# Four stacked cross-attention layers over masked context, in token groups

A Trainium2 kernel in raw Bass, and a series of changes to it. Each change is traced through the code, then its result is given.

The kernel runs four cross-attention layers, `L0` to `L3`, over 64 batches, in eight groups of eight; seven groups run in a `Fori` loop and the last is peeled. Of five engine streams, the PE, Scalar and Vector ones follow shared step lists: `PROLOGUE` prepares weights and the first group's operands, and `ORDER` runs one group while its front steps prepare the next. Each `P` step is one PE fill of a `proj` PSUM bank, which raises `proj_full`; the Scalar or Vector engine copies it out and raises `proj_free`. `p_count` turns a step's place in the list into a bank and a running count, with `P_BASE` as the count the prologue leaves behind. `scores`, `turned` and `weighted` are further two-bank rings, Sync loads the groups and stores `result`, and Pool builds the mixing matrices, spreads the keys and, inside the loop, normalises the next group.

## The inputs

The reference program's inputs, by name, type and shape:

~~~text
x: float32 [64, 64, 256]
ctx_2048: float32 [64, 64, 256]
mask_BxS2_bf1: bool [64, 64]
L0_xattn_Wn: float32 [64, 64]
L0_xattn_bn: float32 [64]
L0_xattn_Wm: float32 [64, 64]
L0_xattn_bm: float32 [64]
L0_xattn_Wl: float32 [64, 64]
L0_xattn_bl: float32 [64]
L0_xattn_Wo: float32 [64, 64]
L0_xattn_bo: float32 [64]
L1_xattn_Wq: float32 [256, 256]
L1_xattn_Wk: float32 [256, 256]
L1_xattn_Wv: float32 [256, 256]
L1_xattn_Wo: float32 [256, 256]
L1_xattn_ln_gamma: float32 [256]
L1_xattn_ln_beta: float32 [256]
L1_xattn_gate: float32 [1]
L2_xattn_Wq: float32 [256, 256]
L2_xattn_Wk: float32 [256, 256]
L2_xattn_Wv: float32 [256, 256]
L2_xattn_Wo: float32 [256, 256]
L2_xattn_ln_gamma: float32 [256]
L2_xattn_ln_beta: float32 [256]
L2_xattn_gate: float32 [1]
L3_xattn_w_q: float32 [256, 256]
L3_xattn_w_k: float32 [256, 256]
L3_xattn_w_v: float32 [256, 256]
L3_xattn_w_o: float32 [256, 256]
L3_xattn_alpha: float32 []
~~~

## The kernel

This version passes the check below. Parts that the changes do not touch are left out, as marked.

~~~python
from contextlib import ExitStack
import concourse.bass as bass
from concourse import mybir
F32 = mybir.dt.float32
F32R = mybir.dt.float32r
U8 = mybir.dt.uint8
ALU = mybir.AluOpType
ACT = mybir.ActivationFunctionType
AX_X = mybir.AxisListType.X
P = 128
B, C, D = 64, 64, 256
NH, HD = 16, 16
GB = 8
NG = B // GB
NP = GB // 2
TOK = GB * C
HALF = TOK // 2
NK = D // P
NJ = NH // 2
EPS = 1e-5
VW = HD * 2 + 1
V0W = C + 1
def group_order(front):
    def p(name, i):
        return [("P", name, i)]
    def at(kind, l, *i):
        return [(kind, l, n) for n in i]
    def S(l, i):
        return at("S", l, i)
    def X(l, i):
        return at("X", l, i)
    def T(l, i):
        return at("T", l, i)
    def A(l, i):
        return at("A", l, i)
    def nxt(step):
        return [step] if front else []
    f = front_order() if front else [[]] * 12
    f = [[s] if s else [] for s in f]
    o = [("SC", 0)]
    o += S(0, 0) + S(0, 1) + X(0, 0) + p("K1", 0) + T(0, 0)
    for b in range(2, GB):
        o += S(0, b) + X(0, b - 1) + A(0, b - 2) + T(0, b - 1)
        o += {3: p("K1", 1), 6: p("Q1", 0), 7: X(0, 7) + p("V1", 0)}.get(b, [])
        o += nxt(("ST", b // 2 - 1)) if b % 2 else []
    o += S(1, 0) + A(0, 6) + T(0, 7) + S(1, 1) + X(1, 0) + p("V1", 1) + A(0, 7) + nxt(("ST", 3)) + nxt(("MV", 0))
    o += S(1, 2) + X(1, 1) + p("K2", 0) + S(1, 3) + p("Q1", 1) + T(1, 0) + X(1, 2) + p("K2", 1)
    o += A(1, 0) + S(1, 4) + X(1, 3) + S(1, 5) + T(1, 1) + X(1, 4)
    o += S(1, 6) + A(1, 1) + X(1, 5) + S(1, 7) + T(1, 2) + X(1, 6) + p("V2", 0) + p("AT1", 0)
    o += A(1, 2) + X(1, 7) + p("O1", 0) + T(1, 3) + p("V2", 1) + p("Q2", 0)
    o += A(1, 3) + S(2, 0) + S(2, 1) + X(2, 0) + p("AT1", 1) + p("K3", 0)
    o += S(2, 2) + X(2, 1) + p("O1", 1) + S(2, 3) + T(2, 0) + X(2, 2) + p("K3", 1) + p("Q2", 1)
    o += A(2, 0) + S(2, 4) + X(2, 3) + S(2, 5) + T(2, 1) + X(2, 4)
    o += S(2, 6) + A(2, 1) + X(2, 5) + S(2, 7) + T(2, 2) + X(2, 6) + p("V3", 0) + p("AT2", 0)
    o += A(2, 2) + X(2, 7) + p("O2", 0) + T(2, 3) + p("V3", 1)
    o += A(2, 3) + S(3, 0) + p("AT2", 1) + f[0] + f[1] + p("O2", 1) + X(3, 0) + f[2] + f[3]
    o += S(3, 1) + T(3, 0) + p("XN", 0) + X(3, 1) + f[4] + f[5] + p("XN", 1) + T(3, 1) + p("PV", 0) + f[6] + f[7]
    return o + p("PV", 1) + f[8] + f[9] + f[10] + f[11]
def front_order():
    return [("P", n, i) for n in ("xT", "cT", "nT", "Mn", "Mm", "V0") for i in range(2)]
def prologue_order():
    def p(*names):
        return [("P", n, 0) for n in names]
    f = front_order()
    o = p("W0T") + f[0:2] + [("ST", n) for n in range(NP)] + [("MV", 0)] + p("MS") + f[2:4] + [("NM", 0), ("TG", 0)]
    o += p("Wq1", "Wk1", "Wv1") + f[4:8] + p("Wq2", "Wk2", "Wv2") + [("KB", 1)] + p("Wo3T", "M3", "Wo1", "VW3", "W0")
    o += [("KB", 2)] + p("VB1", "Wo2", "VB2")
    return o + f[8:]
def build(nc, x, ctx_in, mask, w, cst, out):
    ORDER = group_order(True)
    LAST_ORDER = group_order(False)
    PROLOGUE = prologue_order()
    FRONT = front_order()
    SPLIT_WEIGHTS = [s for s in PROLOGUE if s[0] == "P" and s not in FRONT and (s[1][0] == "W" and s[1][1] in "qkv" or s[1] in ("Wo1", "Wo2", "M3", "VW3"))]
    def numbered(order, kind):
        n, at = 0, {}
        for s in order:
            if kind == "A" and s[0] == "A" and s[1] == 0:
                at[s] = n
                n += s[2] % 2
            elif s[0] == kind:
                per = {"T": {1: 2, 2: 2}, "A": {1: 2, 2: 2}}.get(kind, {}).get(s[1], 1)
                at[s] = n
                n += per
        return at, n
    p_at, p_n = numbered(ORDER, "P")
    p_at_last, _ = numbered(LAST_ORDER, "P")
    p_at_pro, p_n_pro = numbered(PROLOGUE, "P")
    s_at, s_n = numbered(ORDER, "S")
    t_at, t_n = numbered(ORDER, "T")
    a_at, a_n = numbered(ORDER, "A")
    assert p_n % 2 == 0 and p_n_pro % 2 == 0 and s_n % 2 == 0 and t_n % 2 == 0 and a_n % 2 == 0
    P_BASE = p_n_pro // 2
    def p_count(g, step, last):
        if g is None:
            n = p_at_pro[step]
            return n % 2, n // 2 + 1
        n = (p_at_last if last else p_at)[step]
        return n % 2, g * (p_n // 2) + (P_BASE + n // 2 + 1)
    def ring_count(g, n, total):
        fills = g * (total // 2) + (n // 2 + 1)
        return n % 2, fills, g * (total // 2) + (n // 2 + 2)
    with ExitStack() as stack:
        def sb(name, shape, dt=F32):
            return stack.enter_context(nc.sbuf_tensor(name, shape, dt))
        def pair_of(name, shape):
            return sb(name + "_hi", shape, F32R), sb(name + "_lo", shape, F32R)
        def sem(name):
            return stack.enter_context(nc.semaphore(name))
        def bank(name):
            return stack.enter_context(nc.psum_tensor(name, [P, 512], F32))
        const = sb("const", [P, 2 * P + 6])
# ... lines 113 to 120 left out
        work = sb("work", [P, 12, NK * D])
        raw = {n: work[:, i, :].rearrange("o (k h) -> o k h", k=NK)
               for i, n in enumerate(("q1", "k1", "v1", "o1", "q2", "k2", "v2", "o2", "q3", "k3", "v3", "o3"))}
        wT = {n: pair_of(f"wT_{n}", [P, NK, D]) for n in ("q1", "k1", "v1", "o1", "q2", "k2", "v2", "o2", "k3", "v3")}
# ... lines 125 to 167 left out
        probs = work[:, 0:4, :]
        probsT = work[:, 4:8, :]
        recip = sb("recip", [P, 2, 8])
        x_scaled = sb("x_scaled", [P, 2, 2, C])
        attn = xT[:].rearrange("t k n -> t (k n)").rearrange("t (p h j d) -> t p h j d", p=NP, h=2, j=NJ)
        attnT = pair_of("attnT", [P, 2, HALF])
        k3T = sb("k3T", [P, NK, TOK])
        v3 = sb("v3", [P, NP, D])
        sums3 = sb("sums3", [P, 2, 2])
        recip3 = sb("recip3", [P, 2, 2])
        probs3 = sb("probs3", [P, NP, 2, C])
        result = sb("result", [P, NP, D])
        v_bias_wide = result[:, 2:4, :].rearrange("p l (m c) -> p l m c", m=NK)
        bias_product = shifted[:, :, D:2 * D]
        bl_wide, bo_row = result[:, 0, 0:P], result[:, 1, 0:C]
        proj = [bank("proj0"), bank("proj1")]
        scores = [bank("scores0"), bank("scores1")]
        turned = [bank("turned0"), bank("turned1")]
        weighted = [bank("weighted0"), bank("weighted1")]
        proj_full, proj_free = [sem(f"proj_full{i}") for i in range(2)], [sem(f"proj_free{i}") for i in range(2)]
        scores_full, scores_free = [sem(f"scores_full{i}") for i in range(2)], [sem(f"scores_free{i}") for i in range(2)]
        turned_full, turned_free = [sem(f"turned_full{i}") for i in range(2)], [sem(f"turned_free{i}") for i in range(2)]
        weighted_full, weighted_free = [sem(f"weighted_full{i}") for i in range(2)], [sem(f"weighted_free{i}") for i in range(2)]
        b0_loaded = sem("b0_loaded")
        w0_loaded, w3_loaded, w1_loaded, w2_loaded = sem("w0_loaded"), sem("w3_loaded"), sem("w1_loaded"), sem("w2_loaded")
        const_loaded, mask_loaded, scales_loaded = sem("const_loaded"), sem("mask_loaded"), sem("scales_loaded")
        group_loaded = sem("group_loaded")
        cleared, w0_ready = sem("cleared"), sem("w0_ready")
        mask_ready, mix_col_ready, mask_sum_ready = sem("mask_ready"), sem("mix_col_ready"), sem("mask_sum_ready")
        tanh_ready, bl_ready = sem("tanh_ready"), sem("bl_ready")
        pool_held, sp_held, dve_held, act_held = sem("pool_held"), sem("sp_held"), sem("dve_held"), sem("act_held")
        sum_columns_ready = sem("sum_columns_ready")
        w_hi, o_sorted_ready = sem("w_hi"), sem("o_sorted_ready")
        stats_ready, mv_ready = sem("stats_ready"), sem("mv_ready")
        ve_ready, rstd_ready, normed = sem("ve_ready"), sem("rstd_ready"), sem("normed")
        mix_step, mix_ready = sem("mix_step"), sem("mix_ready")
        half_ready = sem("half_ready")
        ctx_hi, k_spread, kv_ready = sem("ctx_hi"), sem("k_spread"), sem("kv_ready")
        bias_step, o_bias_ready = sem("bias_step"), sem("o_bias_ready")
        rowmax, exps, recip_ready, state_sum, state_hi, state_split = sem("rowmax"), sem("exps"), sem("recip_ready"), sem("state_sum"), sem("state_hi"), sem("state_split")
        attn_hi, sums_ready, probs3_ready, stored = sem("attn_hi"), sem("sums_ready"), sem("probs3_ready"), sem("stored")
        result_free = sem("result_free")
        x_g = x.rearrange("(g p h) c d -> g (h c) p d", p=NP, h=2)
        c_g = ctx_in.rearrange("(g p h) c d -> g (h c) p d", p=NP, h=2)
        y_g = out.rearrange("(g q p h) c d -> g q (h c) p d", q=2, p=2, h=2)
        m_g = mask.rearrange("(g k) s -> g (k s)", k=GB)
        blk = stack.enter_context(nc.Block())
        def w_in(m):
            return m.rearrange("(k p) h -> p k h", p=P)
        @blk.sync
        def _(sp):
            def hold(signal, n):
                sp.wait_ge(signal, n)
                sp.sem_inc(sp_held, 1)
            def load_group(g):
                sp.dma_start(mrow_u8[:].rearrange("r p k -> r (p k)"),
                             m_g[g].unsqueeze(0).broadcast_to([P, TOK])).then_inc(group_loaded, 16)
                sp.dma_start(x_raw[:], x_g[g]).then_inc(group_loaded, 16)
                sp.dma_start(c_raw[:], c_g[g]).then_inc(group_loaded, 16)
            def iteration(g, last):
                if not last:
                    for i in range(2):
                        hold(proj_full[i], g * (p_n // 2) + P_BASE)
                    hold(normed, g + 1)
                    hold(mix_ready, g + 1)
                    load_group(g + 1)
                for q in range(2):
                    i, n = p_count(g, ("P", "PV", q), last)
                    hold(proj_free[i], n)
                    sp.dma_start(y_g[g, q], result[:, 2 * q:2 * q + 2, :]).then_inc(stored, 16)
                sp.wait_ge(stored, 32 * g + 32)
                sp.sem_inc(result_free, 1)
            sp.dma_start(const[:], cst).then_inc(const_loaded, 16)
            sp.dma_start(mask_u8[:], mask.rearrange("(p h) s -> p (h s)", h=2)).then_inc(mask_loaded, 16)
            load_group(0)
            for n in "qkvo":
                sp.dma_start(raw[n + "1"][:], w_in(w[f"L1_xattn_W{n}"])).then_inc(w1_loaded, 16)
            for l in (1, 2):
                for k in range(NK):
                    sp.dma_start(gamma[:, l - 1, k:k + 1], w[f"L{l}_xattn_ln_gamma"][P * k:P * k + P].unsqueeze(1)).then_inc(scales_loaded, 16)
                sp.dma_start(beta_row[:, l - 1, :], w[f"L{l}_xattn_ln_beta"].unsqueeze(0).broadcast_to([P, D])).then_inc(scales_loaded, 16)
                sp.dma_start(gates[:, l - 1:l], w[f"L{l}_xattn_gate"].unsqueeze(0).broadcast_to([P, 1])).then_inc(scales_loaded, 16)
            sp.dma_start(gates[:, 2:3], w["L3_xattn_alpha"].unsqueeze(0).broadcast_to([P, 1])).then_inc(scales_loaded, 16)
            for n in "qkvo":
                sp.dma_start(raw[n + "2"][:], w_in(w[f"L2_xattn_W{n}"])).then_inc(w2_loaded, 16)
            for i, n in enumerate(("bn", "bm", "bl")):
                sp.dma_start(w0_cols[:, i:i + 1], w[f"L0_xattn_{n}"].unsqueeze(1).unsqueeze(0).broadcast_to([2, C, 1])).then_inc(b0_loaded, 16)
            sp.dma_start(bo_row, w["L0_xattn_bo"].unsqueeze(0).broadcast_to([P, C])).then_inc(b0_loaded, 16)
            sp.sem_inc(result_free, 1)
            with sp.Fori(0, NG - 1) as g:
                iteration(g, False)
            iteration(NG - 1, True)
        @blk.tensor
        def _(pe):
            def split_product(o, lhs, rhs, first, last):
                (lh, ll), (rh, rl) = lhs, rhs
                pe.matmul(o, lh, rh, start=first, stop=False)
                pe.matmul(o, lh, rl, start=False, stop=False)
                return pe.matmul(o, ll, rh, start=False, stop=last)
            def cut(hl, *index):
                return hl[0][index], hl[1][index]
            ALL = slice(None)
            def features_by_tokens(o, wname, m, operand):
                for k in range(NK):
                    mm_ = split_product(o, cut(wT[wname], ALL, k, slice(P * m, P * m + P)), cut(operand, ALL, k, ALL),
                                        k == 0, k == NK - 1)
                return mm_
            def half_group(o, wname, operand):
                for m in range(NK):
                    mm_ = features_by_tokens(o[:, HALF * m:HALF * m + HALF], wname, m, operand)
                return mm_
            def tokens_by_features(o, operand, wname, p):
                for k in range(NK):
                    mm_ = split_product(o, cut(operand, ALL, k, slice(P * p, P * p + P)), cut(wT[wname], ALL, k, ALL),
                                        k == 0, k == NK - 1)
                return mm_
            def wait_copied(g, last, steps, filling=None):
                base = 0 if g is None else g * (p_n // 2)
                need = {}
                for step in steps:
                    bk, n = p_count(None if g is None else 0, step, last)
                    need[bk] = max(need.get(bk, 0), n)
                if filling:
                    bk, n = p_count(None if g is None else 0, filling, last)
                    need[bk] = max(need.get(bk, 0), n - 1)
                for bk, n in need.items():
                    if n:
                        pe.wait_ge(proj_free[bk], base + n)
            def proj_step(g, step, last):
                _, name, i = step
                bk, n = p_count(g, step, last)
                o = proj[bk]
                wait_copied(g, last, [("P", "AT" + name[1], i)] if name in ("O1", "O2") else [], filling=step)
                if name == "xT":
                    if i == 0 and g is None:
                        pe.wait_ge(group_loaded, 48)
                    elif i == 0:
                        pe.wait_ge(group_loaded, g * 48 + 96)
                    for p in range(NP):
                        mm_ = pe.transpose(o[:, P * p:P * p + P], x_raw[:, p, P * i:P * i + P], ident)
                elif name == "cT":
                    for p in range(NP):
                        mm_ = pe.transpose(o[:, P * p:P * p + P], c_raw[:, p, P * i:P * i + P], ident)
                elif name == "nT":
                    if i == 0:
                        pe.wait_ge(normed, 1 if g is None else g + 2)
                        pe.wait_ge(mix_ready, 1 if g is None else g + 2)
                    for p in range(NP):
                        mm_ = pe.matmul(o[:, P * p:P * p + P], c_norm[:, p, P * i:P * i + P], mix[:, p, :],
                                        start=True, stop=True)
                elif name in ("Mn", "Mm"):
                    src, wi = (x_norm, 0) if name == "Mn" else (c_norm, 1)
                    for q in range(2):
                        mm_ = pe.matmul(o[:, D * q:D * q + D], w0T[:, wi, :], src[:, 2 * i + q, :], start=True, stop=True)
                elif name == "V0":
                    for q in range(2):
                        for s in range(2):
# ... lines 325 to 337 left out
                elif name in ("AT1", "AT2"):
                    for q in range(2):
                        p = 2 * i + q
                        for c in range(2):
                            ba, _, na = ring_count(g, a_at[("A", int(name[2]), p)] + c, a_n)
                            pe.wait_ge(weighted_free[ba], na)
                        for h in range(2):
                            mm_ = pe.transpose(o[:, (2 * q + h) * P:(2 * q + h + 1) * P],
                                               attn[:, p, h].rearrange("t j d -> t (j d)"), ident)
                elif name in ("O1", "O2"):
                    mm_ = half_group(o, f"o{name[1]}", attnT)
                elif name == "XN":
                    for q in range(2):
                        p = 2 * i + q
                        for k in range(NK):
                            mm_ = pe.transpose(o[:, D * q + P * k:D * q + P * k + P], state[:, k, P * p:P * p + P], ident)
                elif name == "PV":
                    bt, _, nt = ring_count(g, t_at[("T", 3, i)], t_n)
                    pe.wait_ge(turned_free[bt], nt)
                    for q in range(2):
                        p = 2 * i + q
                        mm_ = pe.matmul(o[:, D * q:D * q + D], probsT[:, i, P * q:P * q + P], v3[:, p, :], start=True, stop=True)
                mm_.then_inc(proj_full[bk], 1)
            def weight_step(step):
                name = step[1]
                bk, n = p_count(None, step, False)
                o = proj[bk]
                wait_copied(None, False, {"W0": [("P", "W0T", 0)], "VW3": [("P", "Wo3T", 0)]}.get(name, []), filling=step)
                if name == "W0T":
                    pe.wait_ge(const_loaded, 16)
                    pe.wait_ge(w0_ready, 2)
                    pe.wait_ge(mask_ready, 1)
                    for i in range(3):
                        pe.transpose(o[:, P * i:P * i + P], w0_bd[:, i, :], ident)
                    mm_ = pe.transpose(o[:, 3 * P:3 * P + B // 2], mask_f[:], ident[0:B // 2, 0:B // 2])
                elif name == "W0":
                    pe.wait_ge(bl_ready, 1)
                    pe.matmul(o[:, 0:P], bl_wide, w0T[:, 2, :], start=True, stop=True)
                    mm_ = pe.matmul(o[:, P:2 * P], w0_bd[:, 3, :], w0T[:, 2, :], start=True, stop=True)
                elif name == "MS":
                    mm_ = pe.matmul(o[:, 0:B // 2], block, mask_col[:], start=True, stop=True)
                elif name == "Wo3T":
                    pe.wait_ge(w3_loaded, 64)
                    for k in range(NK):
                        for m in range(NK):
                            mm_ = pe.transpose(o[:, D * k + P * m:D * k + P * m + P], raw["o3"][:, m, P * k:P * k + P], ident)
                elif name == "M3":
                    for k in range(NK):
                        for m in range(NK):
                            mm_ = pe.matmul(o[:, D * k:D * k + D], raw["k3"][:, m, P * k:P * k + P], raw["q3"][:, m, :],
                                            start=m == 0, stop=m == NK - 1)
                elif name == "VW3":
                    for k in range(NK):
                        for m in range(NK):
                            mm_ = pe.matmul(o[:, D * k:D * k + D], raw["v3"][:, m, P * k:P * k + P], wo3T[:, m, :],
                                            start=m == 0, stop=m == NK - 1)
                elif name in ("VB1", "VB2"):
                    l = int(name[2])
                    pe.wait_ge(bias_step, 2 * l)
                    for m in range(NK):
                        mm_ = pe.transpose(o[:, P * m:P * m + P], v_bias_wide[:, l - 1, m, :], ident)
                else:
                    which, l = name[1], name[2]
                    if which == "q":
                        pe.wait_ge(w1_loaded if l == "1" else w2_loaded, 64)
                    src = raw[which + l] if which != "o" else o_sorted[int(l) - 1]
                    if which == "o":
                        pe.wait_ge(o_sorted_ready, int(l))
                    for k in range(NK):
                        for m in range(NK):
                            mm_ = pe.transpose(o[:, D * k + P * m:D * k + P * m + P], src[:, m, P * k:P * k + P], ident)
                mm_.then_inc(proj_full[bk], 1)
            def scores_step(g, step, last):
                _, l, i = step
# ... lines 412 to 414 left out
                if l == 0:
                    if i == 0:
                        for r in range(2):
                            pe.wait_ge(proj_free[r], g * (p_n // 2) + (P_BASE - 1))
                    h = C * (i % 2)
                    for u in range(2):
# ... lines 421 to 430 left out
                else:
                    wait_copied(g, last, [("P", "O2", i), ("P", "K3", 0), ("P", "K3", 1)])
                    for q in range(2):
                        p = 2 * i + q
# ... lines 435 to 462 left out
            def weighted_step(g, step, last):
                _, l, i = step
                for c in range(2 if l in (1, 2) else 1):
# ... lines 466 to 472 left out
                    if l == 0:
                        if i == 0:
                            for r in range(2):
                                pe.wait_ge(proj_free[r], g * (p_n // 2) + P_BASE)
                        for u in range(2):
                            for s in range(2):
# ... lines 479 to 481 left out
                    else:
                        if l == 1 and i == 0 and c == 0:
                            pe.wait_ge(sum_columns_ready, g + 1)
                        if i % 2 == 0 and c == 0:
                            wait_copied(g, last, [("P", f"V{l}", i // 2)])
                        e = probsT[:, 2 * (i % 2) + c, :].rearrange("k (j t) -> k j t", t=P)
# ... lines 488 to 492 left out
            def iteration(g, last):
                for step in (LAST_ORDER if last else ORDER):
                    if step[0] == "P":
                        proj_step(g, step, last)
                    elif step[0] == "S":
                        scores_step(g, step, last)
                    elif step[0] == "T":
                        turn_step(g, step)
                    elif step[0] == "A":
                        weighted_step(g, step, last)
            for free in scores_free + turned_free + weighted_free:
                pe.sem_inc(free, 1)
            for step in PROLOGUE:
                if step in FRONT:
                    proj_step(None, step, False)
                elif step[0] == "P":
                    weight_step(step)
            pe.wait_ge(cleared, 1)
            with pe.Fori(0, NG - 1) as g:
                iteration(g, False)
            iteration(NG - 1, True)
        @blk.scalar
        def _(act):
            def full(g, step, last):
                bk, n = p_count(g, step, last)
                act.wait_ge(proj_full[bk], n)
                return proj[bk], proj_free[bk]
            def proj_step(g, step, last):
                _, name, i = step
                if name == "xT":
                    o, free = full(g, step, last)
                    act.activation(xT[:, i, :], o[:], ACT.Copy).then_inc(free, 1)
                elif name in ("cT", "nT"):
                    o, _ = full(g, step, last)
                    act.activation((cT if name == "cT" else nT)[0][:, i, :], o[:], ACT.Copy).then_inc(ctx_hi, 1)
                elif name in ("Mn", "Mm"):
                    o, free = full(g, step, last)
                    if g is None:
                        act.wait_ge(b0_loaded, 64)
                    dst, col = (mn, 0) if name == "Mn" else (mm, 1)
                    act.activation(dst[:, 2 * i:2 * i + 2, :], o[:].rearrange("c (q t) -> c q t", q=2), ACT.Identity,
                                   bias=w0_cols[:, col:col + 1]).then_inc(free, 1)
# ... lines 535 to 587 left out
            def turn_step(g, step):
                _, l, i = step
                for c in range(2 if l in (1, 2) else 1):
# ... lines 591 to 593 left out
                    width = 512 if l < 3 else D
                    act.activation(probsT[:, slot, 0:width], turned[bk][:, 0:width], ACT.Copy).then_inc(turned_free[bk], 1)
            def weight_step(step):
                name = step[1]
                if name in ("W0T", "W0", "MS", "VB1", "VB2"):
                    return
                o, free = full(None, step, False)
                v = o[:].rearrange("h (k m) -> h k m", k=NK)
                if name == "Wo3T":
                    act.activation(wo3T, v, ACT.Identity, scale=gates[:, 2:3]).then_inc(free, 1)
                elif name == "M3":
                    act.activation(wT["k3"][0][:], v, ACT.Copy, scale=D ** -0.5).then_inc(w_hi, 1)
                elif name == "VW3":
                    act.activation(wT["v3"][0][:], v, ACT.Copy).then_inc(w_hi, 1)
                else:
                    which, l = name[1], int(name[2])
                    if which == "o":
                        act.activation(wT[which + name[2]][0][:], v, ACT.Identity, scale=tgates[:, l - 1:l]).then_inc(w_hi, 1)
                    elif which == "q":
                        act.activation(wT[which + name[2]][0][:], v, ACT.Copy).then_inc(w_hi, 1)
                    else:
                        for k in range(NK):
                            ins = act.activation(wT[which + name[2]][0][:, k, :], v[:, k, :], ACT.Identity,
                                                 scale=gamma[:, l - 1, k:k + 1])
                        ins.then_inc(w_hi, 1)
            def iteration(g, last):
                for step in (LAST_ORDER if last else ORDER):
                    if step[0] == "P":
                        proj_step(g, step, last)
                    elif step[0] == "X":
                        exp_step(g, step)
                    elif step[0] == "T":
                        turn_step(g, step)
# ... lines 627 to 641 left out
        def _(dve):
            def full(g, step, last):
                bk, n = p_count(g, step, last)
                dve.wait_ge(proj_full[bk], n)
                return proj[bk], proj_free[bk], n
            def split_state(g, h, nth):
# ... lines 648 to 652 left out
            def proj_step(g, step, last):
                _, name, i = step
                if name == "V0":
                    o, free, _ = full(g, step, last)
                    for q in range(2):
                        b = 4 * i + 2 * q
                        ins = dve.tensor_tensor(v0[:, b:b + 2, :, 0:C].rearrange("k b s c -> k s b c"),
                                                o[:, D * q:D * q + D].rearrange("k (s b c) -> k s b c", s=2, b=2),
                                                v0_bias[:].unsqueeze(1).broadcast_to([P, 2, 2, C]), ALU.add)
                    ins.then_inc(free, 1)
                elif name in ("cT", "nT"):
                    o, free, _ = full(g, step, last)
                    hi, lo = cT if name == "cT" else nT
                    n = 2 * (name == "nT") + i + 1
                    dve.wait_ge(ctx_hi, n if g is None else 4 * g + (4 + n))
                    dve.tensor_tensor(lo[:, i, :], o[:], hi[:, i, :].bitcast(F32), ALU.subtract).then_inc(free, 1)
                elif name in ("AT1", "AT2"):
                    o, free, _ = full(g, step, last)
                    dve.wait_ge(attn_hi, 4 * g + (2 * int(name[2]) - 1 + i))
                    dve.tensor_tensor(attnT[1][:].rearrange("f q (b t) -> f q b t", t=C),
                                      o[:].rearrange("f (b q t) -> f q b t", q=2, t=C),
                                      attnT[0][:].bitcast(F32).rearrange("f q (b t) -> f q b t", t=C),
                                      ALU.subtract).then_inc(free, 1)
                elif name in ("O1", "O2"):
                    o, free, n = full(g, step, last)
                    l = int(name[1])
                    for k in range(NK):
                        half = state[:, k, HALF * i:HALF * i + HALF]
                        ins = dve.scalar_tensor_tensor(out=half, in0=o[:, HALF * k:HALF * k + HALF], scalar=o_bias[:, l - 1, k:k + 1],
                                                       in1=half, op0=ALU.add, op1=ALU.add)
                    ins.then_inc(free, 1)
                    if name == "O1":
                        dve.wait_ge(free, n)
                        split_state(g, i, 2 + i)
                elif name == "PV":
                    o, free, _ = full(g, step, last)
                    bx, nx = p_count(g, ("P", "XN", i), last)
                    dve.wait_ge(proj_free[bx], nx)
                    r = result[:, 2 * i:2 * i + 2, :]
                    dve.tensor_tensor(r, o[:].rearrange("s (q h) -> s q h", q=2), r, ALU.add).then_inc(free, 1)
# ... lines 693 to 734 left out
            def weighted_step(g, step):
                _, l, i = step
                if l == 0:
# ... lines 738 to 751 left out
                    dve.tensor_tensor(state[:, :, toks].rearrange("f u (h c) -> f h u c", h=2), x_scaled[:],
                                      xT[:, :, toks].rearrange("f u (h c) -> f h u c", h=2), ALU.add).then_inc(state_sum, 1)
                    if p % 2:
                        dve.wait_ge(state_sum, 4 * g + (p + 1))
# ... lines 756 to 771 left out
            def stats_step(g, p):
                if p == 0:
                    dve.wait_ge(group_loaded, 48 if g is None else 48 * g + 96)
                for t, src in ((p, x_raw), (NP + p, c_raw)):
                    ins = dve.bn_stats(stats[:, t, :], src[:, p, :])
                ins.then_inc(stats_ready, 1)
            def moments_step(g):
                dve.wait_ge(stats_ready, NP if g is None else NP * g + 2 * NP)
                dve.sem_inc(dve_held, 1)
                for t in range(2 * NP):
# ... lines 782 to 790 left out
            def weight_step(step):
                name = step[1]
                if name == "Wo3T":
                    return
                o, free, n = full(None, step, False)
                if name == "W0T":
                    dve.tensor_copy(mask_col[:], o[:, 3 * P:3 * P + B // 2])
                    dve.tensor_copy(w0T[:], o[:, 0:3 * P].rearrange("a (i b) -> a i b", i=3)).then_inc(free, 1)
                elif name == "W0":
                    dve.tensor_tensor(v0_bias[:], o[:, 0:P].rearrange("k (h c) -> k h c", h=2),
                                      bo_row.unsqueeze(1).broadcast_to([P, 2, C]), ALU.add)
                    dve.tensor_copy(wv0[:], o[:, P:2 * P]).then_inc(free, 1)
                elif name == "MS":
                    dve.tensor_scalar(mask_sum[:], o[:, 0:B // 2], 0.5, None, ALU.max).then_inc(free, 1)
                    dve.wait_ge(free, n)
                    dve.reciprocal(mix_col[:], mask_sum[:]).then_inc(mask_sum_ready, 1)
                    dve.wait_ge(mask_sum_ready, 1)
                    dve.tensor_tensor(mix_col[:], mix_col[:], mask_col[:], ALU.mult).then_inc(mix_col_ready, 1)
                    dve.wait_ge(mix_col_ready, 1)
                elif name in ("VB1", "VB2"):
                    l = int(name[2])
                    dve.tensor_tensor(bias_product[:], raw[f"o{l}"][:], o[:, 0:D].unsqueeze(1).broadcast_to([P, NK, D]),
                                      ALU.mult).then_inc(free, 1)
                    dve.wait_ge(free, n)
                    dve.reduce_sum(o_bias[:, l - 1, :], bias_product[:], AX_X).then_inc(o_bias_ready, 1)
                    dve.wait_ge(o_bias_ready, 2 * l - 1)
                    dve.tensor_scalar(o_bias[:, l - 1, :], o_bias[:, l - 1, :], tgates[:, l - 1:l], None,
                                      ALU.mult).then_inc(o_bias_ready, 1)
                else:
                    v = o[:].rearrange("h (k m) -> h k m", k=NK)
                    key = {"M3": "k3", "VW3": "v3"}.get(name, name[1:])
                    hi, lo = wT[key]
                    dve.wait_ge(w_hi, SPLIT_WEIGHTS.index(step) + 1)
                    for k in range(NK):
                        if name[1] in "kv":
                            scalar = gamma[:, int(name[2]) - 1, k:k + 1]
                        else:
                            scalar = D ** -0.5 if name == "M3" else tgates[:, int(name[2]) - 1:int(name[2])] if name[1] == "o" else 1.0
                        ins = dve.scalar_tensor_tensor(out=lo[:, k, :], in0=v[:, k, :], scalar=scalar, in1=hi[:, k, :].bitcast(F32),
                                                       op0=ALU.mult, op1=ALU.subtract)
                    ins.then_inc(free, 1)
            def iteration(g, last):
                for step in (LAST_ORDER if last else ORDER):
                    if step[0] == "P":
                        proj_step(g, step, last)
                    elif step[0] == "S":
                        scores_step(g, step)
                    elif step[0] == "X" and step[1] == 3:
                        normalise3(g, step[2])
                    elif step[0] == "A":
                        weighted_step(g, step)
                    elif step[0] == "ST":
                        stats_step(g, step[1])
                    elif step[0] == "MV":
                        moments_step(g)
                    elif step[0] == "SC":
                        sum_columns(g)
# ... lines 848 to 891 left out
        def _(pool):
            def hold(signal, n):
                pool.wait_ge(signal, n)
                pool.sem_inc(pool_held, 1)
            def spread_keys(g, l, last):
                for i in range(NK):
                    bk, n = p_count(g, ("P", f"K{l}", i), last)
                    pool.wait_ge(proj_free[bk], n)
                    each = [P, GB, 4, C]
                    pool.tensor_tensor(kbd[l - 1][:, i], k_tmp[:, i, :].rearrange("p (b s) -> p b s", s=C).unsqueeze(2).broadcast_to(each),
                                       own_slot.unsqueeze(1).unsqueeze(3).broadcast_to(each), ALU.mult).then_inc(k_spread, 1)
            def deviations(nth):
                hold(mv_ready, nth)
                pool.tensor_scalar(var_eps[:], mean_var[:, :, 1], EPS, None, ALU.add).then_inc(ve_ready, 1)
                pool.wait_ge(ve_ready, nth)
                pool.tensor_tensor(rstd[:], var_eps[:], half_neg[:], ALU.pow).then_inc(rstd_ready, 1)
            def front(g):
                nth = 1 if g is None else g + 2
                hold(group_loaded, 48 * nth)
                pairs = slice(0, NP) if g is None else bass.ds(NP * g + NP, NP)
                each = [P, NP, P]
                if g is None:
                    w0T_bank, n = p_count(None, ("P", "W0T", 0), False)
                    hold(proj_free[w0T_bank], n)
                pool.tensor_scalar(drop_row[:], mrow_u8[:], -1.0, 1.0, ALU.mult, ALU.add).then_inc(mix_step, 1)
                pool.tensor_tensor(mix[:], ident.unsqueeze(1).broadcast_to(each),
                                   mask_col[:, pairs].unsqueeze(2).broadcast_to(each), ALU.mult).then_inc(mix_step, 1)
                if g is None:
                    deviations(nth)
                if g is None:
                    hold(mix_col_ready, 1)
                hold(mix_step, 4 * nth - 2)
                pool.tensor_tensor(drop_row[:], drop_row[:], mix_col[:, pairs].unsqueeze(2).broadcast_to(each),
                                   ALU.mult).then_inc(mix_step, 1)
                pool.wait_ge(mix_step, 4 * nth - 1)
                pool.tensor_tensor(drop_row[:], drop_row[:], block.unsqueeze(1).broadcast_to(each),
                                   ALU.mult).then_inc(mix_step, 1)
                pool.wait_ge(mix_step, 4 * nth)
                pool.tensor_tensor(mix[:], drop_row[:], mix[:], ALU.add).then_inc(mix_ready, 1)
                if g is None:
                    return
                deviations(nth)
                hold(rstd_ready, nth)
                for t in list(range(NP, 2 * NP)) + list(range(NP)):
                    src, dst = (x_raw, x_norm) if t < NP else (c_raw, c_norm)
                    ins = pool.tensor_scalar(dst[:, t % NP, :], src[:, t % NP, :], mean_var[:, t, 0:1], rstd[:, t:t + 1],
                                             ALU.subtract, ALU.mult)
                ins.then_inc(normed, 1)
            for n in "qkvo":
                pool.dma_start(raw[n + "3"][:], w_in(w[f"L3_xattn_w_{n}"])).then_inc(w3_loaded, 16)
            for t in (v2[0], v2[1], probs3):
                pool.memset(t[:], 0.0)
            pool.memset(v0[:, :, :, C], 1.0).then_inc(cleared, 1)
            pool.memset(half_neg[:], -0.5).then_inc(half_ready, 1)
            pool.wait_ge(half_ready, 1)
            front(None)
            pool.wait_ge(scales_loaded, 9 * 16)
            for l, loaded in ((1, w1_loaded), (2, w2_loaded)):
                hold(loaded, 64)
                for m in range(NK):
                    ins = pool.tensor_copy(o_sorted[l - 1][:, m, :].rearrange("o (q j d) -> o q j d", q=2, d=HD),
                                           raw[f"o{l}"][:, m, :].rearrange("o (j q d) -> o q j d", q=2, d=HD))
                ins.then_inc(o_sorted_ready, 1)
                for n, name in enumerate("kv"):
                    pool.tensor_tensor(kv_product[:, 2 * l - 2 + n], raw[f"{name}{l}"][:],
                                       beta_row[:, l - 1, :].unsqueeze(1).broadcast_to([P, NK, D]), ALU.mult).then_inc(kv_ready, 1)
            pool.sem_inc(k_spread, 2)
            with pool.Fori(0, NG - 1) as g:
                spread_keys(g, 1, False)
                front(g)
                spread_keys(g, 2, False)
            for l in (1, 2):
                spread_keys(NG - 1, l, True)
_WEIGHTS = ['L0_xattn_Wn', 'L0_xattn_bn', 'L0_xattn_Wm', 'L0_xattn_bm', 'L0_xattn_Wl', 'L0_xattn_bl', 'L0_xattn_Wo',
# ... lines 966 to 969 left out
def kernel(**inputs):
# ... lines 971 to 976 left out
    def dram(name, a):
        a = _np.ascontiguousarray(a)
        arrays[f"in_{name}_dram"] = a
        return nc.dram_tensor(f"in_{name}_dram", a.shape, _mybir.dt.from_np(a.dtype), kind="ExternalInput").ap()
# ... lines 981 to 989 left out
    y = nc.dram_tensor("out_0_dram", (B, C, D), F32, kind="ExternalOutput").ap()
# ... lines 991 to 994 left out
~~~

## The check

Each version is built for the chip and then run in the instruction-level simulator with its race detector on. The run must end, and the outputs must be finite and agree with the reference within bounds. A version can fail by a data race (a PSUM bank conflict among them), a semaphore race, a deadlock, NaN or inf, wrong values, a read of memory that it has not written, or a refusal by the build. The simulator fills memory that was never written with NaN and refuses most reads of bytes that still belong to an earlier tile.

## Change 1, to the kernel above

This one passes the check and is taken as given; some later changes start from it.

~~~diff
--- before.py
+++ after.py
@@ -297,7 +297,10 @@
                 _, name, i = step
                 bk, n = p_count(g, step, last)
                 o = proj[bk]
-                wait_copied(g, last, [("P", "AT" + name[1], i)] if name in ("O1", "O2") else [], filling=step)
+                used = [("P", "AT" + name[1], i)] if name in ("O1", "O2") else []
+                if g is None and name in ("Mn", "Mm", "V0"):
+                    used = [("P", "W0" if name == "V0" else "W0T", 0)]
+                wait_copied(g, last, used, filling=step)
                 if name == "xT":
                     if i == 0 and g is None:
                         pe.wait_ge(group_loaded, 48)
~~~

## Change 2, to the kernel above

~~~diff
--- before.py
+++ after.py
@@ -89,12 +89,14 @@
     s_at, s_n = numbered(ORDER, "S")
     t_at, t_n = numbered(ORDER, "T")
     a_at, a_n = numbered(ORDER, "A")
-    assert p_n % 2 == 0 and p_n_pro % 2 == 0 and s_n % 2 == 0 and t_n % 2 == 0 and a_n % 2 == 0
-    P_BASE = p_n_pro // 2
+    assert p_n % 2 == 0 and s_n % 2 == 0 and t_n % 2 == 0 and a_n % 2 == 0
+    PRO_FILLS = [(p_n_pro + 7 - i) // 8 for i in range(8)]
+    P_BASE = PRO_FILLS[0]
+    assert P_BASE == PRO_FILLS[1] > 1
     def p_count(g, step, last):
         if g is None:
             n = p_at_pro[step]
-            return n % 2, n // 2 + 1
+            return n % 8, n // 8 + 1
         n = (p_at_last if last else p_at)[step]
         return n % 2, g * (p_n // 2) + (P_BASE + n // 2 + 1)
     def ring_count(g, n, total):
@@ -180,11 +182,11 @@
         v_bias_wide = result[:, 2:4, :].rearrange("p l (m c) -> p l m c", m=NK)
         bias_product = shifted[:, :, D:2 * D]
         bl_wide, bo_row = result[:, 0, 0:P], result[:, 1, 0:C]
-        proj = [bank("proj0"), bank("proj1")]
         scores = [bank("scores0"), bank("scores1")]
         turned = [bank("turned0"), bank("turned1")]
         weighted = [bank("weighted0"), bank("weighted1")]
-        proj_full, proj_free = [sem(f"proj_full{i}") for i in range(2)], [sem(f"proj_free{i}") for i in range(2)]
+        proj = [bank("proj0"), bank("proj1")] + scores + turned + weighted
+        proj_full, proj_free = [sem(f"proj_full{i}") for i in range(8)], [sem(f"proj_free{i}") for i in range(8)]
         scores_full, scores_free = [sem(f"scores_full{i}") for i in range(2)], [sem(f"scores_free{i}") for i in range(2)]
         turned_full, turned_free = [sem(f"turned_full{i}") for i in range(2)], [sem(f"turned_free{i}") for i in range(2)]
         weighted_full, weighted_free = [sem(f"weighted_full{i}") for i in range(2)], [sem(f"weighted_free{i}") for i in range(2)]
@@ -254,6 +256,8 @@
                 sp.dma_start(w0_cols[:, i:i + 1], w[f"L0_xattn_{n}"].unsqueeze(1).unsqueeze(0).broadcast_to([2, C, 1])).then_inc(b0_loaded, 16)
             sp.dma_start(bo_row, w["L0_xattn_bo"].unsqueeze(0).broadcast_to([P, C])).then_inc(b0_loaded, 16)
             sp.sem_inc(result_free, 1)
+            for i in range(8):
+                sp.wait_ge(proj_full[i], PRO_FILLS[i])
             with sp.Fori(0, NG - 1) as g:
                 iteration(g, False)
             iteration(NG - 1, True)
@@ -507,6 +511,8 @@
                     proj_step(None, step, False)
                 elif step[0] == "P":
                     weight_step(step)
+            for i in range(8):
+                pe.wait_ge(proj_free[i], PRO_FILLS[i])
             pe.wait_ge(cleared, 1)
             with pe.Fori(0, NG - 1) as g:
                 iteration(g, False)
@@ -937,11 +943,11 @@
                     ins = pool.tensor_scalar(dst[:, t % NP, :], src[:, t % NP, :], mean_var[:, t, 0:1], rstd[:, t:t + 1],
                                              ALU.subtract, ALU.mult)
                 ins.then_inc(normed, 1)
-            for n in "qkvo":
-                pool.dma_start(raw[n + "3"][:], w_in(w[f"L3_xattn_w_{n}"])).then_inc(w3_loaded, 16)
             for t in (v2[0], v2[1], probs3):
                 pool.memset(t[:], 0.0)
             pool.memset(v0[:, :, :, C], 1.0).then_inc(cleared, 1)
+            for n in "qkvo":
+                pool.dma_start(raw[n + "3"][:], w_in(w[f"L3_xattn_w_{n}"])).then_inc(w3_loaded, 16)
             pool.memset(half_neg[:], -0.5).then_inc(half_ready, 1)
             pool.wait_ge(half_ready, 1)
             front(None)
~~~

The prologue's fills rotate over all eight PSUM banks instead of two, with new per-bank totals and end-of-prologue waits, and the `w3_loaded` DMAs are issued after Pool's first four memsets. Two things are to be checked: whether `mask_col` is copied out of the `W0T` fill before `MS` reads it, and whether the `W0` fill is copied out before `V0` uses its results.

`W0T` is fill 0 of `PROLOGUE`, `xT` takes fills 1 and 2, and `MS` is fill 3. The Vector engine writes `mask_col` out of the `W0T` bank, and `MS` reads `mask_col[:]` on the PE. Under `n % 2`, `xT` 1 refilled bank 0 and waited for `proj_free[0]` at 1, which held `MS` behind that copy. Under `n % 8`, fills 0 to 3 are first fills of four banks: `n - 1` is 0, and `if n:` emits nothing. `MS` has no entry in the dictionary of `weight_step`. The PE's remaining waits before `MS` belong to `W0T` and `xT` 0 and cover loaded or prepared inputs. The read and the write of `mask_col` are unordered.

`W0` is fill 20, count 3 of bank 4. `V0` waits for count 3 of banks 2 and 3, which belong to `Wo1` and `VW3`. The PE also passes the `bias_step` waits of `VB1` and `VB2`, whose increments are not printed. `MS` comes 17 fills before `W0`, so the race on `mask_col` is met first.

Verdict: it fails with a data race.

Result: the version failed with a data race.

~~~text
RaceCondition: Single-core race (core 0)
WRITE(mask_col) without proper synchronization with prior op READ(mask_col) which is PE instruction #13, but this WRITE is only synchronized with PE instructions through #4.
Prior Instruction I-173 :  PE Matmult out=[dt.float32@scores1_set:[[512, 128], [1, 32]]] in=[dt.float32@mask_col_set:[[32, 128], [1, 32]], dt.float32@const_set+128:[[262, 128], [1, 128]]] start_tensor_calc=True stop_tensor_calc=True tile_size=(128, 128) tile_position=(0, 0)  update:S[proj_full3]++1
Current Instruction I-2437 : DVE TensorCopy wait:S[proj_full0]>=1 out=[dt.float32@mask_col_set:[[32, 128], [1, 32]]] in=[dt.float32@proj0_set+384:[[512, 128], [1, 32]]] 
~~~

## Change 3, to the kernel above

~~~diff
--- before.py
+++ after.py
@@ -89,8 +89,10 @@
     s_at, s_n = numbered(ORDER, "S")
     t_at, t_n = numbered(ORDER, "T")
     a_at, a_n = numbered(ORDER, "A")
-    assert p_n % 2 == 0 and p_n_pro % 2 == 0 and s_n % 2 == 0 and t_n % 2 == 0 and a_n % 2 == 0
-    P_BASE = p_n_pro // 2
+    assert p_n % 2 == 0 and s_n % 2 == 0 and t_n % 2 == 0 and a_n % 2 == 0
+    PRO_FILLS = [(p_n_pro + 7 - i) // 8 for i in range(8)]
+    P_BASE = PRO_FILLS[0]
+    assert P_BASE == PRO_FILLS[1] > 1
     def p_count(g, step, last):
         if g is None:
             n = p_at_pro[step]
~~~

`P_BASE` is now derived from an eight-bank count of prologue fills, while `p_count` and the `proj` list keep two banks. Two things are to be checked: whether `P_BASE` equals the increments the prologue leaves on `proj_full[0]` and `proj_full[1]`, and whether the loop's `proj_free` waits hold off reuse until the intended fill is copied out.

The prologue still alternates two banks: `p_count(None, ...)` returns `n % 2, n // 2 + 1`, so its 28 fills leave 14 increments on each of `proj_full[0]` and `proj_full[1]`. `PRO_FILLS` is `(35 - i) // 8`, or 4, 4, 4, 4, 3, 3, 3, 3. The assertion `P_BASE == PRO_FILLS[1] > 1` holds, and `P_BASE` is 4, ten too low.

`K1` 0 is the first `P` step of `ORDER`, physically fill 15 of bank 0, but `p_count` gives it count 5. In `spread_keys(0, 1, False)` Pool waits for `proj_free[0]` at 5 and then reads `k_tmp[:, i, :]`. Count 5 is the copy-out of prologue fill 8, `Wv1`. The PE issues `K1` 0 only after all 28 prologue fills and the first layer-0 scores, so this wait no longer holds Pool's read of `k_tmp` until keys are stored there.

The Scalar and Vector copy-outs and Sync's holds use the same low counts. The copying engines first drain the prologue's fills, whereas Pool copies none and enters its loop two products after it raises `o_sorted_ready` to 2, for which the PE's fill 22, `Wo2`, still waits, so its read of unwritten memory comes first.

Verdict: it reads memory that it has not written, or goes out of bounds.

Result: the version read memory that it had not written, or went out of bounds.

~~~text
RuntimeError: Attempt to read data for sbuf tensor k_tmp (id: 68) accessed memory that's uninitialized
~~~

## Change 4, to the kernel above

~~~diff
--- before.py
+++ after.py
@@ -35,27 +35,27 @@
         return at("A", l, i)
     def nxt(step):
         return [step] if front else []
-    f = front_order() if front else [[]] * 12
-    f = [[s] if s else [] for s in f]
+    def f(name, i):
+        return nxt(("P", name, i))
     o = [("SC", 0)]
     o += S(0, 0) + S(0, 1) + X(0, 0) + p("K1", 0) + T(0, 0)
     for b in range(2, GB):
-        o += S(0, b) + X(0, b - 1) + A(0, b - 2) + T(0, b - 1)
-        o += {3: p("K1", 1), 6: p("Q1", 0), 7: X(0, 7) + p("V1", 0)}.get(b, [])
+        o += S(0, b) + (X(0, b - 1) if b < 7 else []) + A(0, b - 2) + T(0, b - 1)
+        o += {3: p("K1", 1), 6: X(0, 6) + p("Q1", 0), 7: X(0, 7) + p("V1", 0)}.get(b, [])
         o += nxt(("ST", b // 2 - 1)) if b % 2 else []
     o += S(1, 0) + A(0, 6) + T(0, 7) + S(1, 1) + X(1, 0) + p("V1", 1) + A(0, 7) + nxt(("ST", 3)) + nxt(("MV", 0))
     o += S(1, 2) + X(1, 1) + p("K2", 0) + S(1, 3) + p("Q1", 1) + T(1, 0) + X(1, 2) + p("K2", 1)
     o += A(1, 0) + S(1, 4) + X(1, 3) + S(1, 5) + T(1, 1) + X(1, 4)
-    o += S(1, 6) + A(1, 1) + X(1, 5) + S(1, 7) + T(1, 2) + X(1, 6) + p("V2", 0) + p("AT1", 0)
-    o += A(1, 2) + X(1, 7) + p("O1", 0) + T(1, 3) + p("V2", 1) + p("Q2", 0)
-    o += A(1, 3) + S(2, 0) + S(2, 1) + X(2, 0) + p("AT1", 1) + p("K3", 0)
-    o += S(2, 2) + X(2, 1) + p("O1", 1) + S(2, 3) + T(2, 0) + X(2, 2) + p("K3", 1) + p("Q2", 1)
-    o += A(2, 0) + S(2, 4) + X(2, 3) + S(2, 5) + T(2, 1) + X(2, 4)
-    o += S(2, 6) + A(2, 1) + X(2, 5) + S(2, 7) + T(2, 2) + X(2, 6) + p("V3", 0) + p("AT2", 0)
-    o += A(2, 2) + X(2, 7) + p("O2", 0) + T(2, 3) + p("V3", 1)
-    o += A(2, 3) + S(3, 0) + p("AT2", 1) + f[0] + f[1] + p("O2", 1) + X(3, 0) + f[2] + f[3]
-    o += S(3, 1) + T(3, 0) + p("XN", 0) + X(3, 1) + f[4] + f[5] + p("XN", 1) + T(3, 1) + p("PV", 0) + f[6] + f[7]
-    return o + p("PV", 1) + f[8] + f[9] + f[10] + f[11]
+    o += S(1, 6) + A(1, 1) + X(1, 5) + S(1, 7) + T(1, 2) + X(1, 6) + p("K3", 0) + p("AT1", 0)
+    o += A(1, 2) + X(1, 7) + p("O1", 0) + T(1, 3) + p("V2", 0)
+    o += A(1, 3) + p("Q2", 0) + p("V2", 1) + S(2, 0) + S(2, 1) + X(2, 0) + p("AT1", 1) + p("K3", 1)
+    o += S(2, 2) + X(2, 1) + p("O1", 1) + S(2, 3) + T(2, 0) + X(2, 2) + p("V3", 0)
+    o += A(2, 0) + p("Q2", 1) + X(2, 3) + p("V3", 1) + S(2, 4) + S(2, 5) + T(2, 1) + X(2, 4)
+    o += S(2, 6) + A(2, 1) + X(2, 5) + S(2, 7) + T(2, 2) + X(2, 6) + f("Mn", 0) + p("AT2", 0)
+    o += A(2, 2) + X(2, 7) + p("O2", 0) + T(2, 3) + f("Mn", 1)
+    o += A(2, 3) + S(3, 0) + f("xT", 0) + f("xT", 1) + X(3, 0) + p("AT2", 1) + f("Mm", 0) + f("cT", 0) + f("cT", 1)
+    o += p("O2", 1) + f("nT", 0) + f("nT", 1) + p("XN", 0) + T(3, 0) + S(3, 1) + X(3, 1) + f("Mm", 1)
+    return o + p("PV", 0) + p("XN", 1) + f("V0", 0) + T(3, 1) + f("V0", 1) + p("PV", 1)
 def front_order():
     return [("P", n, i) for n in ("xT", "cT", "nT", "Mn", "Mm", "V0") for i in range(2)]
 def prologue_order():
~~~

`group_order` is rearranged: the `K3` and `V3` projections move earlier, and the next group's front steps are interleaved in a new order with layers two and three. Two things are to be checked: whether `x_norm` and `c_norm` are complete for the next group when `Mn` and `Mm` read them, and whether every `AT2` transpose has read `attn` before `xT`, which shares its storage, is rewritten.

The PE's only printed `normed` wait stands in the `nT` branch under `if i == 0`. The new list puts `Mn` 0, `Mn` 1 and `Mm` 0 ahead of `nT` 0, so that wait no longer covers them. Pool runs `front(g)` ahead of `spread_keys(g, 2, False)`, and the PE lines that consume those keys are not printed. The second place decides on printed lines alone.

`attn` is a view of `xT` with 256 columns per `p`, so `xT[:, 1, :]` holds `attn[:, 2]` and `attn[:, 3]`. `AT2` 1 reads those planes after waiting on `weighted_free` for `A(2, 2)` and `A(2, 3)`. The list now reads `A(2,3) + S(3,0) + f("xT", 0) + f("xT", 1) + X(3,0) + p("AT2", 1)`. `xT` 1 is `P` step 25, and its bank wait reaches no further than step 23, `Mn` 1. The Scalar engine then waits for `proj_full[1]` and writes `xT[:, 1, :]`. Nothing orders that write against the Vector engine's store for `A(2, 3)`, and `AT2` 1 has not read the planes. `xT` is written in a race.

Verdict: it fails with a data race.

Result: the version failed with a data race.

~~~text
RaceCondition: Single-core race (core 0)
WRITE(xT) without proper synchronization with prior op WRITE(xT) which is DVE instruction #209, but this WRITE is only synchronized with DVE instructions through #207.
Prior Instruction I-2997 : DVE TensorTensor wait:S[recip_ready]>=R[DVE_tmp_2994] out=[dt.float32@xT_set+768:[[1024, 64], [16, 4], [128, 2], [1, 16]]] in=[dt.float32@weighted0_set:[[512, 64], [33, 8], [1, 16]], dt.float32@recip_set:[[16, 64], [1, 8], [0, 16]]] op=AluOpType.mult 
Current Instruction I-2190 : ACT Activation wait:S[proj_full1]>=R[Activation_tmp_2185] out=[dt.float32@xT_set+512:[[1024, 128], [1, 512]]] in=[dt.float32@proj1_set:[[512, 128], [1, 512]], 0, 1, 0] func=ActivationFunctionType.Copy  update:S[proj_free1]++1
~~~

## Change 5, on top of change 1

~~~diff
--- before.py
+++ after.py
@@ -89,12 +89,14 @@
     s_at, s_n = numbered(ORDER, "S")
     t_at, t_n = numbered(ORDER, "T")
     a_at, a_n = numbered(ORDER, "A")
-    assert p_n % 2 == 0 and p_n_pro % 2 == 0 and s_n % 2 == 0 and t_n % 2 == 0 and a_n % 2 == 0
-    P_BASE = p_n_pro // 2
+    assert p_n % 2 == 0 and s_n % 2 == 0 and t_n % 2 == 0 and a_n % 2 == 0
+    PRO_FILLS = [(p_n_pro + 7 - i) // 8 for i in range(8)]
+    P_BASE = PRO_FILLS[0]
+    assert P_BASE == PRO_FILLS[1] > 1
     def p_count(g, step, last):
         if g is None:
             n = p_at_pro[step]
-            return n % 2, n // 2 + 1
+            return n % 8, n // 8 + 1
         n = (p_at_last if last else p_at)[step]
         return n % 2, g * (p_n // 2) + (P_BASE + n // 2 + 1)
     def ring_count(g, n, total):
@@ -180,11 +182,11 @@
         v_bias_wide = result[:, 2:4, :].rearrange("p l (m c) -> p l m c", m=NK)
         bias_product = shifted[:, :, D:2 * D]
         bl_wide, bo_row = result[:, 0, 0:P], result[:, 1, 0:C]
-        proj = [bank("proj0"), bank("proj1")]
         scores = [bank("scores0"), bank("scores1")]
         turned = [bank("turned0"), bank("turned1")]
         weighted = [bank("weighted0"), bank("weighted1")]
-        proj_full, proj_free = [sem(f"proj_full{i}") for i in range(2)], [sem(f"proj_free{i}") for i in range(2)]
+        proj = [bank("proj0"), bank("proj1")] + scores + turned + weighted
+        proj_full, proj_free = [sem(f"proj_full{i}") for i in range(8)], [sem(f"proj_free{i}") for i in range(8)]
         scores_full, scores_free = [sem(f"scores_full{i}") for i in range(2)], [sem(f"scores_free{i}") for i in range(2)]
         turned_full, turned_free = [sem(f"turned_full{i}") for i in range(2)], [sem(f"turned_free{i}") for i in range(2)]
         weighted_full, weighted_free = [sem(f"weighted_full{i}") for i in range(2)], [sem(f"weighted_free{i}") for i in range(2)]
@@ -254,6 +256,8 @@
                 sp.dma_start(w0_cols[:, i:i + 1], w[f"L0_xattn_{n}"].unsqueeze(1).unsqueeze(0).broadcast_to([2, C, 1])).then_inc(b0_loaded, 16)
             sp.dma_start(bo_row, w["L0_xattn_bo"].unsqueeze(0).broadcast_to([P, C])).then_inc(b0_loaded, 16)
             sp.sem_inc(result_free, 1)
+            for i in range(8):
+                sp.wait_ge(proj_full[i], PRO_FILLS[i])
             with sp.Fori(0, NG - 1) as g:
                 iteration(g, False)
             iteration(NG - 1, True)
@@ -365,7 +369,7 @@
                 name = step[1]
                 bk, n = p_count(None, step, False)
                 o = proj[bk]
-                wait_copied(None, False, {"W0": [("P", "W0T", 0)], "VW3": [("P", "Wo3T", 0)]}.get(name, []), filling=step)
+                wait_copied(None, False, {"W0": [("P", "W0T", 0)], "MS": [("P", "W0T", 0)], "VW3": [("P", "Wo3T", 0)]}.get(name, []), filling=step)
                 if name == "W0T":
                     pe.wait_ge(const_loaded, 16)
                     pe.wait_ge(w0_ready, 2)
@@ -510,6 +514,8 @@
                     proj_step(None, step, False)
                 elif step[0] == "P":
                     weight_step(step)
+            for i in range(8):
+                pe.wait_ge(proj_free[i], PRO_FILLS[i])
             pe.wait_ge(cleared, 1)
             with pe.Fori(0, NG - 1) as g:
                 iteration(g, False)
@@ -940,11 +946,11 @@
                     ins = pool.tensor_scalar(dst[:, t % NP, :], src[:, t % NP, :], mean_var[:, t, 0:1], rstd[:, t:t + 1],
                                              ALU.subtract, ALU.mult)
                 ins.then_inc(normed, 1)
-            for n in "qkvo":
-                pool.dma_start(raw[n + "3"][:], w_in(w[f"L3_xattn_w_{n}"])).then_inc(w3_loaded, 16)
             for t in (v2[0], v2[1], probs3):
                 pool.memset(t[:], 0.0)
             pool.memset(v0[:, :, :, C], 1.0).then_inc(cleared, 1)
+            for n in "qkvo":
+                pool.dma_start(raw[n + "3"][:], w_in(w[f"L3_xattn_w_{n}"])).then_inc(w3_loaded, 16)
             pool.memset(half_neg[:], -0.5).then_inc(half_ready, 1)
             pool.wait_ge(half_ready, 1)
             front(None)
~~~

The prologue's fills rotate over eight PSUM banks, with an explicit `W0T` wait for `MS`, per-bank waits before the loops on Sync and the tensor engine, and later `w3_loaded` DMAs. Two things are to be checked: whether every prologue result is copied out before a later step reads it, and whether `P_BASE` and `PRO_FILLS` match the counts `proj_full` and `proj_free` reach.

`PROLOGUE` has 28 fills, now in bank `n % 8`. `W0T` is count 1 of bank 0, and `MS`, `Mn`, `Mm` and `W0` all wait for `proj_free[0]` at 1 or more before they read `mask_col` or `w0T`. `VW3` waits for `Wo3T`, fill 16, at `proj_free[0]` 3, and `V0` waits for `W0`, fill 20, at `proj_free[4]` 3. Every fill also asks for `n - 1` on its own bank. Before the loop the PE waits for all eight `proj_free`, so the `scores`, `turned` and `weighted` banks are drained before their rings use them.

`PRO_FILLS` is `(35 - i) // 8`: 4 for banks 0 to 3 and 3 for banks 4 to 7, which sums to 28. `P_BASE` is 4, so the loop's first fills of banks 0 and 1 count 5, and 40 steps add 20 per group. Sync's eight `proj_full` waits put `load_group(1)` behind every prologue fill, `V0` on banks 2 and 3 included. Sync has issued all its prologue loads by then, so the waits close no circle.

Verdict: it passes the check.

Result: the version passed the check.

## Change 6, on top of change 1

~~~diff
--- before.py
+++ after.py
@@ -94,7 +94,7 @@
     def p_count(g, step, last):
         if g is None:
             n = p_at_pro[step]
-            return n % 2, n // 2 + 1
+            return n % 8, n // 8 + 1
         n = (p_at_last if last else p_at)[step]
         return n % 2, g * (p_n // 2) + (P_BASE + n // 2 + 1)
     def ring_count(g, n, total):
@@ -180,11 +180,11 @@
         v_bias_wide = result[:, 2:4, :].rearrange("p l (m c) -> p l m c", m=NK)
         bias_product = shifted[:, :, D:2 * D]
         bl_wide, bo_row = result[:, 0, 0:P], result[:, 1, 0:C]
-        proj = [bank("proj0"), bank("proj1")]
         scores = [bank("scores0"), bank("scores1")]
         turned = [bank("turned0"), bank("turned1")]
         weighted = [bank("weighted0"), bank("weighted1")]
-        proj_full, proj_free = [sem(f"proj_full{i}") for i in range(2)], [sem(f"proj_free{i}") for i in range(2)]
+        proj = [bank("proj0"), bank("proj1")] + scores + turned + weighted
+        proj_full, proj_free = [sem(f"proj_full{i}") for i in range(8)], [sem(f"proj_free{i}") for i in range(8)]
         scores_full, scores_free = [sem(f"scores_full{i}") for i in range(2)], [sem(f"scores_free{i}") for i in range(2)]
         turned_full, turned_free = [sem(f"turned_full{i}") for i in range(2)], [sem(f"turned_free{i}") for i in range(2)]
         weighted_full, weighted_free = [sem(f"weighted_full{i}") for i in range(2)], [sem(f"weighted_free{i}") for i in range(2)]
@@ -940,11 +940,11 @@
                     ins = pool.tensor_scalar(dst[:, t % NP, :], src[:, t % NP, :], mean_var[:, t, 0:1], rstd[:, t:t + 1],
                                              ALU.subtract, ALU.mult)
                 ins.then_inc(normed, 1)
-            for n in "qkvo":
-                pool.dma_start(raw[n + "3"][:], w_in(w[f"L3_xattn_w_{n}"])).then_inc(w3_loaded, 16)
             for t in (v2[0], v2[1], probs3):
                 pool.memset(t[:], 0.0)
             pool.memset(v0[:, :, :, C], 1.0).then_inc(cleared, 1)
+            for n in "qkvo":
+                pool.dma_start(raw[n + "3"][:], w_in(w[f"L3_xattn_w_{n}"])).then_inc(w3_loaded, 16)
             pool.memset(half_neg[:], -0.5).then_inc(half_ready, 1)
             pool.wait_ge(half_ready, 1)
             front(None)
~~~

The prologue's fills rotate over eight PSUM banks and the `w3_loaded` DMAs follow Pool's first four memsets, while `P_BASE` stays at `p_n_pro // 2`. Two things are to be checked: whether `mask_col` is copied out of the `W0T` fill before `MS` reads it, and whether `proj_free[0]` and `proj_free[1]` can reach the counts that the loop builds on `P_BASE`.

`W0T`, `xT` 0, `xT` 1 and `MS` are fills 0 to 3, and `n % 8` gives each its own bank with count 1. `n - 1` is 0 for all four, so `wait_copied` emits no wait. The dictionary in `weight_step` names `W0` and `VW3`, not `MS`, and the `used` entries of the version it starts from apply to `Mn`, `Mm` and `V0`, the first of them fill 11. The Vector engine writes `mask_col` from bank 0 once `proj_full[0]` is 1, while `MS` reads `mask_col[:]` with no `proj_free[0]` wait ahead of it on the PE. The read and the write race.

The prologue puts four fills in bank 0 (0, 8, 16, 24) and four in bank 1. `P_BASE` is 14, and at its first layer-0 scores step the PE waits for `proj_free[r]` at `P_BASE - 1` = 13. The next fill of bank 0 is `K1` 0, which the PE issues after that wait, so the count stays at 4. That circle lies beyond all 28 prologue fills; the race on `mask_col` at fill 3 is met first.

Verdict: it fails with a data race.

Result: the version failed with a data race.

~~~text
RaceCondition: Single-core race (core 0)
WRITE(mask_col) without proper synchronization with prior op READ(mask_col) which is PE instruction #13, but this WRITE is only synchronized with PE instructions through #4.
Prior Instruction I-165 :  PE Matmult out=[dt.float32@scores1_set:[[512, 128], [1, 32]]] in=[dt.float32@mask_col_set:[[32, 128], [1, 32]], dt.float32@const_set+128:[[262, 128], [1, 128]]] start_tensor_calc=True stop_tensor_calc=True tile_size=(128, 128) tile_position=(0, 0)  update:S[proj_full3]++1
Current Instruction I-2426 : DVE TensorCopy wait:S[proj_full0]>=1 out=[dt.float32@mask_col_set:[[32, 128], [1, 32]]] in=[dt.float32@proj0_set+384:[[512, 128], [1, 32]]] 
~~~
